# A change to a kernel

A Trainium2 kernel in raw Bass. Each change is traced through the code before it is run; then its result is given, and at the end why.

## The inputs

From the reference program:

~~~python
kernel_name = 'mk_decoder_preln_d1_seqx_r8_5b6403'
~~~

The reference program's inputs, by name, type and shape:

~~~text
x: float32 [32, 128, 128]
ctx_1024: float32 [32, 77, 128]
L0_attn_Wq: float32 [128, 128]
L0_attn_bq: float32 [128]
L0_attn_Wk: float32 [128, 128]
L0_attn_bk: float32 [128]
L0_attn_Wv: float32 [128, 128]
L0_attn_bv: float32 [128]
L0_attn_Wp: float32 [128, 128]
L0_attn_bp: float32 [128]
L0_xattn_Wq: float32 [128, 128]
L0_xattn_bq: float32 [128]
L0_xattn_Wk: float32 [128, 128]
L0_xattn_bk: float32 [128]
L0_xattn_Wv: float32 [128, 128]
L0_xattn_bv: float32 [128]
L0_xattn_Wo: float32 [128, 128]
L0_xattn_bo: float32 [128]
L0_ffn_Wg: float32 [128, 8]
L0_ffn_bg: float32 [8]
L0_ffn_W1: float32 [8, 128, 512]
L0_ffn_b1: float32 [8, 512]
L0_ffn_W2: float32 [8, 512, 128]
L0_ffn_b2: float32 [8, 128]
L0_ffn_gamma: float32 [128]
L0_ffn_beta: float32 [128]
~~~

## The kernel

This version passes the check below. Parts that the changes do not touch are left out, as marked.

~~~python
import concourse.bass as bass
from concourse import mybir
from contextlib import ExitStack
F32 = mybir.dt.float32
F16 = mybir.dt.float16
BF16 = mybir.dt.bfloat16
I32 = mybir.dt.int32
U32 = mybir.dt.uint32
ALU = mybir.AluOpType
ACT = mybir.ActivationFunctionType
AX = mybir.AxisListType
P = 128
SEQS, L, D, LC = 32, 128, 128, 77
H, HD = 16, 8
GS = 4
NG = SEQS // GS
TOK = GS * L
CTOK = GS * LC
NJ, NB = 4, 4
VW = 32
VG = 16
SCALE = 1.0 / 8.0 ** 0.5
EPS = 1e-5
E, HID = 8, 512
NTOK = SEQS * L
TOPK = 2
HC = HID // P
REGION = NTOK + P
ROUND = 8
NT = -(-((NTOK * TOPK) // P + E - 1) // ROUND) * ROUND
# ... lines 31 to 39 stand in the diff
class Step:
    def __init__(self, at, slot, cross):
        self.at, self.slot, self.cross = at, slot, cross
        self.seq = slot - LAG if cross else slot
        self.group, self.i = self.seq // GS, self.seq % GS
        self.keys = LC if cross else L
def steps_of():
    out = []
    for slot in range(SLOTS):
# ... lines 49 to 53 left out
STEPS = steps_of()
NS = len(STEPS)
SELF_STEP = {st.seq: st.at for st in STEPS if not st.cross}
CROSS_STEP = {st.seq: st.at for st in STEPS if st.cross}
def plan():
    items, jobs = {}, {}
    def put(step, turn, name, g):
        items.setdefault((step, turn), []).append((name, g))
    def job(step, what, g):
        jobs.setdefault((step, what), []).append(g)
    for g in range(NG):
# ... lines 65 to 107 stand in the diff
    return ITEMS.get((st.at, j), [])
def jobs_at(step, what):
    return JOBS.get((step, what), [])
FIRST_ITEMS = [(name, g) for g in range(2) for name in ("xnt", "q", "rq", "k", "rk", "v")]
STEP_ITEMS = [it for st in STEPS for j in range(NJ) for it in items_at(st, j)]
TAIL_ITEMS = [(name, NG - 1) for name in ("x3t", "log", "pos")]
ITEM_NO = {it: n for n, it in enumerate(FIRST_ITEMS + STEP_ITEMS + TAIL_ITEMS)}
def item(name, g):
    n = ITEM_NO[(name, g)]
    return n % 2, n // 2 + 1
def decoder_layer(nc, x, ctx_t, w_self, b_self, bp, w_cross, b_cross, bo, wg, bg, w1, b1, w2, b2,
# ... lines 119 to 121 left out
    with stack:
        def sb(name, shape, dt=F32):
            return stack.enter_context(nc.sbuf_tensor(name, shape, dt))
        def pb(name, shape, dt=F32):
            return stack.enter_context(nc.psum_tensor(name, shape, dt))
        def sem(name):
            return stack.enter_context(nc.semaphore(name))
        x_rows = x.rearrange("(g i) l d -> l g i d", i=GS)
        out_rows = out.rearrange("s l d -> l s d")
        routed = nc.dram_tensor("routed", (SPARE + P, PAYW), F32, kind="Internal").ap()
        expert_out = nc.dram_tensor("expert_out", (YROWS + P, D), F32, kind="Internal").ap()
        def parts_in_dram(name, width):
            return nc.dram_tensor(name, (2, P, width), F16, kind="Internal").ap()
        q_parts, k_parts = parts_in_dram("q_parts", TOK), parts_in_dram("k_parts", TOK)
        q2_parts, k2_parts = parts_in_dram("q2_parts", TOK), parts_in_dram("k2_parts", CTOK)
# ... lines 137 to 146 left out
        onesr = sb("onesr", [P, NB, P], BF16)
        idf = sb("idf", [P, P])
# ... lines 149 to 156 stand in the diff
        ebaser, iota8 = etab[:, 0, :], etab[:, 1, :]
# ... lines 158 to 171 stand in the diff
        rpart = sb("rpart", [P, 2, 2, TOK], F16)
        qs = sb("qs", [P, 2, NB, TOK], F16)
        ks = sb("ks", [P, 2, NB, TOK], F16)
        va = sb("va", [P, 2, GS * H * VW + VG])
# ... lines 176 to 184 stand in the diff
        rs2 = sb("rs2", [P, 1])
        xn2 = sb("xn2", [P, 2 * GS, D])
        x2t = sb("x2t", [P, TOK])
        q2part = sb("q2part", [P, 2, TOK], F16)
        q2s = sb("q2s", [P, 2, NB, TOK], F16)
# ... lines 190 to 193 left out
        rden = sb("rden", [P, H])
# ... lines 195 to 202 stand in the diff
        lg = sb("lg", [P, GS, E])
        top = sb("top", [P, GS, 8])
        topi = sb("topi", [P, GS, 8], U32)
        topf = sb("topf", [P, GS, TOPK])
        hot = sb("hot", [P, GS, TOPK, E])
        hotb = sb("hotb", [P, GS, E], BF16)
        gap = sb("gap", [P, GS])
        gexp = sb("gexp", [P, GS])
        gden = sb("gden", [P, GS])
        minus1 = sb("minus1", [P, GS])
        seen = sb("seen", [P, E])
        seenb = sb("seenb", [P, E], BF16)
        gsum = sb("gsum", [P, 2, E])
        slot = sb("slot", [P, GS, E])
        picked = sb("picked", [P, GS, TOPK, E])
        destf = sb("destf", [P, GS, TOPK])
        dest = sb("dest", [P, GS, TOPK], I32)
# ... lines 220 to 253 left out
        S = [pb(f"S{i}", [P, 512]) for i in range(2)]
        ST = [pb(f"ST{i}", [P, 512]) for i in range(2)]
        AV = pb("AV", [P, 512])
        SM = pb("SM", [P, 512])
        W = [pb(f"W{i}", [P, 512]) for i in range(2)]
        SUM = (S[0], S[1], ST[0], ST[1])
        SUMS = AV[:, 0:2 * L]
        PROJ, MAXT, TURNED, ROWS = SM[:, 0:D], SM[:, 0:64].bitcast(BF16), SM[:, 0:2 * L], SM[:, 0:L]
        s_ready = sem("s_ready")
        s_first = sem("s_first")
# ... lines 264 to 275 stand in the diff
        s_nmt = sem("s_nmt")
# ... lines 277 to 280 left out
        s_proj = sem("s_proj")
        s_res = sem("s_res")
# ... lines 283 to 290 left out
        s_raw1 = sem("s_raw1")
# ... lines 292 to 303 left out
        s_xn1 = sem("s_xn1")
        s_parts = sem("s_parts")
        s_x1 = sem("s_x1")
        s_xn2 = sem("s_xn2")
        s_gap = sem("s_gap")
        s_gexp = sem("s_gexp")
        s_keep = [sem(f"s_keep{i}") for i in range(2)]
# ... lines 311 to 321 stand in the diff
        s_out = sem("s_out")
        s_park = {name: sem(f"s_park_{name}") for name in ("q", "k", "q2", "k2")}
        s_rep = {name: sem(f"s_rep_{name}") for name in ("q", "k", "q2", "k2")}
        WARM = 16
# ... lines 326 to 329 left out
        def scat_count(g):
            return 16 * (GS * TOPK * (g + 1) + 1)
# ... lines 332 to 378 left out
        CONSTS = (
            (idb[:, :], ident_bf), (wraw2, w_cross[:, 0:2, :]), (wcross[:, :, :], w_cross[:, 2:4, :]),
            (bcross[:, :], b_cross), (bprow, bp.partition_broadcast(P)), (borow, bo.partition_broadcast(P)),
        ) + tuple((bqk2[32 * b:32 * b + 32, :], by_row(b_cross, 3, b)) for b in range(NB)) + tuple(
            (onesr[32 * j:32 * j + 32, :, :], ones_rows[32 * j:32 * j + 32, j, :, :]) for j in range(NJ))
        LATER = (
            (upperb[:, :], upper), (etab[:, :, :], ebase), (wgs[:, :], wg), (rowid[:, :, :], row_id),
            (bgrow[:, :], bg.partition_broadcast(P)), (b1s[:, :], b1),
# ... lines 387 to 393 stand in the diff
            sp.dma_start(xin[:, 0, :, :], x_rows[:, 0, :, :]).then_inc(s_x[0], 16)
            for dst, src in FIRST:
                sp.dma_start(dst, src).then_inc(s_first, 16)
# ... lines 397 to 410 stand in the diff
                sp.dma_start(ctxb[:, :], ctx_t[:, g * CTOK:(g + 1) * CTOK]).then_inc(s_ctx, 16)
# ... lines 412 to 414 left out
            def spread(name, dram, rows, g, first, last):
                sp.wait_ge(s_park[name], 16 * (g + 1))
                if g >= 2:
                    for k in range(2):
                        sp.wait_ge(s_st[k], NJ // 2 * (last[(g - 2) * GS + GS - 1] + 1))
                for c in range(4):
                    h = c // 2 if first else c % 2
                    sp.dma_start(rows[c::4, :, :], dram[h].rearrange("(b i) n -> i b n", b=NB)).then_inc(s_rep[name], 16)
            def park_q(g):
                sp.wait_ge(s_parts, 2 * g + 1)
                park("q", q_parts, rpart[:, 0, :, :], g)
            def park_k(g):
                sp.wait_ge(s_parts, 2 * g + 2)
                park("k", k_parts, rpart[:, 1, :, :], g)
            def spread_q(g):
# ... lines 430 to 442 stand in the diff
                at = slice(g * GS * D, (g + 1) * GS * D)
                sp.dma_start(xn3all[:, at].rearrange("p (i d) -> p i d", d=D), pay[:, g % 2, :, 0, 0:D]).then_inc(s_keep[g % 2], 16)
            for g in range(2):
                park_q(g)
                park_k(g)
                spread_q(g)
                spread_k(g)
# ... lines 450 to 476 stand in the diff
                    weights(n - 20)
            sp.wait_ge(s_scat, 16)
            sp.dma_start(routed[SPARE:SPARE + P, :], filler[:, :]).then_inc(s_fill, 16)
            sp.wait_ge(s_cnti, 1)
            for e in range(E):
                c = sp.value_load(countsi[0:1, e:e + 1], min_val=0, max_val=NTOK)
                sp.dma_start(routed[bass.ds(c + e * REGION, P), :], filler[:, :]).then_inc(s_fill, 16)
            sp.wait_ge(s_fill, 16 * (E + 1))
            sp.wait_ge(s_scat, scat_count(NG - 1))
            sp.wait_ge(s_tab, 1)
            def load(m, c):
                row = sp.value_load(tab[0:1, 1, bass.ds(m * ROUND + c, 1)], min_val=0, max_val=SPARE)
                sp.dma_start(xr[:, c, :], routed[bass.ds(row, P), :]).then_inc(s_xr[c], 16)
# ... lines 490 to 510 left out
        def _(pe):
            mm = nc.tensor.matmul
# ... lines 513 to 515 left out
            def heads_of(st, j, b):
                rows = slice(32 * j, 32 * j + 32)
# ... lines 518 to 524 left out
            def score(st, p, b):
                q, k = heads_of(st, row_tile(p), b)
                ins = mm(S[p % 2][:, b * st.keys:(b + 1) * st.keys], q, k, start=True, stop=True)
# ... lines 528 to 536 left out
            def shifted(st, m, beside):
# ... lines 538 to 544 left out
                def part(j, b):
                    rows = slice(32 * j, 32 * j + 32)
                    return rows, ST[j % 2][0:st.keys, b * L:(b + 1) * L]
                pair = (2 * m, 2 * m + 1)
                for b in range(NB):
                    for j in pair:
                        rows, o = part(j, b)
# ... lines 552 to 554 left out
                    for j in pair:
                        rows, o = part(j, b)
                        q, k = heads_of(st, j, b)
                        ins = mm(o, k, q, start=False, stop=True)
# ... lines 559 to 562 left out
            def values(st, m):
# ... lines 564 to 577 left out
            def maxima_turned(st):
                pe.wait_ge(s_max, NJ * st.at + NJ)
                if st.at >= 3:
                    pe.wait_ge(s_res, st.at - 2)
                tr(MAXT, nmp[:, st.at % 2, :, :].rearrange("p j c -> p (j c)"), idb[:, :]).then_inc(s_maxt, 1)
            def sums_turned(st):
# ... lines 584 to 586 left out
                else:
                    pe.wait_ge(s_res, st.at)
# ... lines 589 to 593 left out
                tr(ROWS, onorm[:, :, :].rearrange("p h c -> p (h c)"), idf[:, :]).then_inc(s_rows, 1)
# ... lines 595 to 601 stand in the diff
                if c > 1:
                    pe.wait_ge(s_wf[bank], c - 1)
                if name == "xnt":
                    pe.wait_ge(s_xn1, g * GS + GS)
                    for i in range(GS):
                        last = tr(w[:, i * L:(i + 1) * L], xn1[:, i, :], idf[:, :])
# ... lines 608 to 655 left out
            def dense(n, bank):
                some = onesr[:, :, :].rearrange("p b c -> p (b c)")
                for _ in range(n):
                    mm(bank, idb[:, :], some[:, 0:bank.shape[1]], start=True, stop=True)
# ... lines 660 to 685 left out
            pe.wait_ge(s_bvb, 2)
# ... lines 687 to 694 stand in the diff
                if st.at == 0:
# ... lines 696 to 699 left out
            values(STEPS[-1], 1)
# ... lines 701 to 758 left out
        def _(act):
# ... lines 760 to 776 left out
            def rows_out(st):
                act.wait_ge(s_rows, st.at + 1)
                if st.at:
                    act.wait_ge(s_proj, st.at)
                move(onormt[:, :], ROWS, s_onormt)
            def high_part(g, k):
                act.wait_ge(s_sum, 2 * g + k + 1)
                if g:
                    act.wait_ge(s_park["q" if k == 0 else "k"], 16 * g)
                act.activation(rpart[:, k, 0, :], ra[:, k, :], ACT.Copy).then_inc(s_rhi, 1)
            def work(name, g):
                bank, c = item(name, g)
# ... lines 789 to 791 left out
                act.wait_ge(s_w[bank], c)
                if name == "xnt":
                    move(xnt[:, :], w[:, :], s_wf[bank])
                elif name == "v":
                    move(va[:, g % 2, VG:].rearrange("p (n c) -> p n c", c=VW)[:, :, 0:HD],
                         w[:, :].rearrange("p (n c) -> p n c", c=HD), s_wf[bank])
                elif name == "k2":
                    if g:
                        act.wait_ge(s_park["k2"], 16 * g)
# ... lines 801 to 807 stand in the diff
                    move(x2t[:, :], w[:, :], s_wf[bank])
                elif name == "q2":
                    if g:
                        act.wait_ge(s_park["q2"], 16 * g)
                    act.activation(q2part[:, 0, :], w[:, :], ACT.Identity, bias=bqk2[:, 0:1]).then_inc(s_q2hi, 1)
                elif name == "x3t":
                    move(xn3t[:, :], w[:, :], s_wf[bank])
                    act.activation(pay[:, g % 2, :, 1, 0:D], pay[:, g % 2, :, 0, 0:D], ACT.Copy).then_inc(s_copy, 1)
            def gate(g):
                act.wait_ge(s_gap, g + 1)
                act.activation(gexp[:, :], gap[:, :], ACT.Exp).then_inc(s_gexp, 1)
            def step(st):
# ... lines 820 to 826 left out
                if after:
# ... lines 828 to 843 stand in the diff
            act.wait_ge(s_first, 16 * len(FIRST))
# ... lines 845 to 847 left out
            for name, g in FIRST_ITEMS:
                if name == "v":
                    act.wait_ge(s_set, SET_STEPS)
# ... lines 851 to 888 left out
        def _(dve):
            V = nc.vector
            dve.wait_ge(s_ready, 1)
            def bias_rows():
                dve.wait_ge(s_const, 16 * len(CONSTS))
# ... lines 894 to 912 stand in the diff
                if p == 0 and st.at >= 2:
                    dve.wait_ge(s_maxt, st.at - 1)
                V.tensor_reduce(nmp[:, st.at % 2, row_tile(p), 0:NB], S[p % 2][:, 0:NB * st.keys].rearrange("p (b k) -> p b k", b=NB),
                                AX.X, ALU.max, negate=True).then_inc(s_max, 1)
            def norm_rows(st):
# ... lines 918 to 920 left out
                o = TURNED.rearrange("p (h c) -> p h c", c=VG)
                V.reciprocal(rden[:, :], o[:, :, HD:HD + 1].rearrange("p h c -> p (h c)")).then_inc(s_rden, 1)
                dve.wait_ge(s_rden, st.at + 1)
# ... lines 924 to 940 stand in the diff
                dve.wait_ge(s_res, n + 1)
                V.bn_stats(st2[:, n % 2, :], row_of(st)).then_inc(s_raw2, 1)
# ... lines 943 to 945 left out
                V.bn_aggr(mv2[:, n % 2, :], st2[:, n % 2, :]).then_inc(s_x1, 1)
            def work(name, g):
                bank, c = item(name, g)
                w = W[bank]
                w3 = w[:, :].rearrange("p (i l) -> p i l", i=GS)
                if name in ("q", "rq", "k", "rk"):
                    n = ("q", "rq", "k", "rk").index(name)
                    table, to = (sinb, rb) if n % 2 else (cosb, ra)
                    dve.wait_ge(s_w[bank], c)
                    if n % 2 == 0 and g:
                        dve.wait_ge(s_parts, 2 * (g - 1) + n // 2 + 1)
                    V.scalar_tensor_tensor(
                        to[:, n // 2, :].rearrange("p (i l) -> p i l", i=GS), w3, bqk[:, n:n + 1],
                        table[:, :].unsqueeze(1).to_broadcast([P, GS, L]), ALU.add, ALU.mult).then_inc(s_wf[bank], 1)
# ... lines 960 to 976 left out
            def routed_step(g, n, ins, alone=False, wait=True):
                ins.then_inc(s_route, 1)
                if wait and alone:
                    dve.wait_ge(s_route, g * CHOOSE + n)
                elif wait:
                    dve.wait_ge(s_route, g * CHOOSE + n)
            def choose(g, w, bank, c):
                dve.wait_ge(s_w[bank], c)
                V.tensor_tensor(lg[:, :, :], w[:, 0:GS * E].rearrange("p (i e) -> p i e", e=E),
                                bgrow[:, :].unsqueeze(1).to_broadcast([P, GS, E]), ALU.add).then_inc(s_wf[bank], 1)
                dve.wait_ge(s_wf[bank], c)
# ... lines 988 to 991 left out
            def mark(g):
                n = 2 * GS
                dve.wait_ge(s_route, g * CHOOSE + n)
                routed_step(g, n + 1, V.tensor_copy(topf[:, :, :], topi[:, :, 0:TOPK]))
                routed_step(g, n + 2, V.tensor_tensor(
                    hot[:, :, :, :], iota8.unsqueeze(1).unsqueeze(1).to_broadcast([P, GS, TOPK, E]),
# ... lines 998 to 1026 stand in the diff
                    maxima(after, 0)
                    maxima(after, 1)
                if last:
                    residual(last)
                for g in jobs_at(st.at, "mark"):
# ... lines 1032 to 1054 left out
            for name, g in FIRST_ITEMS:
                if (name, g) == ("xnt", 1):
                    statistics(1)
                    normed_group(1)
# ... lines 1059 to 1064 stand in the diff
            for st in STEPS:
                step(st)
# ... lines 1067 to 1070 left out
            residual_statistics(STEPS[-1])
            for name, g in TAIL_ITEMS:
# ... lines 1073 to 1079 stand in the diff
                ins.then_inc(s_tabs, 1)
                nt += 1
                dve.wait_ge(s_tabs, nt)
# ... lines 1083 to 1147 left out
            def chunk_out(n):
# ... lines 1149 to 1156 left out
                V.tensor_tensor(x2all[:, at], xn3all[:, at], x2all[:, at], ALU.add).then_inc(s_fin, 1)
# ... lines 1158 to 1163 left out
        def _(pool):
# ... lines 1165 to 1167 left out
            def set_up():
                G.memset(va[:, :, :], 0.0).then_inc(s_set, 1)
# ... lines 1170 to 1199 stand in the diff
                    pool.wait_ge(s_wf[bank], c)
                G.tensor_tensor(ra[:, k, :], ra[:, k, :], rb[:, k, :], ALU.add).then_inc(s_sum, 1)
            def low_part(g, k):
                pool.wait_ge(s_rhi, 2 * g + k + 1)
                G.tensor_tensor(rpart[:, k, 1, :], ra[:, k, :], rpart[:, k, 0, :], ALU.subtract).then_inc(s_parts, 1)
            def norm_instance(st):
                n = st.at
                mean, var = mv2[:, n % 2, 0:1], mv2[:, n % 2, 1:2]
                pool.wait_ge(s_x1, n + 1)
                G.tensor_scalar(ve2[:, :], var, EPS, None, ALU.add).then_inc(s_nrm2, 1)
                pool.wait_ge(s_nrm2, 2 * n + 1)
# ... lines 1211 to 1219 stand in the diff
                        if g == 0:
                            pool.wait_ge(s_none, 4)
                        if g >= 2:
                            pool.wait_ge(s_scat, scat_count(g - 2))
# ... lines 1224 to 1290 stand in the diff
                turned(0, k)
                low_part(0, k)
            norm_group(1)
# ... lines 1294 to 1312 stand in the diff
            pool.wait_ge(s_fill, 16 * (E + 1))
            for n in range(CHUNKS):
                r = x2all[:, n * FC * D:(n + 1) * FC * D].rearrange("p (s d) -> p s d", d=D)
                G.tensor_tensor(r, r, betar[:, :].unsqueeze(1).to_broadcast([P, FC, D]), ALU.add).then_inc(s_xb, 1)
            def turn(m, c, has):
                if has(0):
# ... lines 1319 to 1322 left out
                    pool.indirect_dma_start(
                        out=expert_out,
                        out_offset=bass.IndirectOffsetOnAxis(ap=xr[:, c % ROUND, D + 1:D + 2].bitcast(U32), axis=0),
                        in_=yw[:, c % 4, :], in_offset=None, bounds_check=YROWS - 1, oob_is_err=False).then_inc(s_sc[c % 4], 16)
            expert_turns(pool, turn)
            def inverse_deviations(n):
                at = slice(n * FC, (n + 1) * FC)
                pool.wait_ge(s_nmean, n + 1)
                G.tensor_scalar(rsf[:, 1, at], mvf[:, at, 1], EPS, None, ALU.add).then_inc(s_rsf, 1)
                pool.wait_ge(s_rsf, 2 * n + 1)
                G.tensor_tensor(rsf[:, 0, at], rsf[:, 1, at], halff[:, at], ALU.pow).then_inc(s_rsf, 1)
# ... lines 1334 to 1344 left out
def layout(inputs):
# ... lines 1346 to 1379 left out
    rows = np.zeros((P, NJ, NB, P), bf16)
# ... lines 1381 to 1405 left out
~~~

## The check

Each version is built for the chip and then run in the instruction-level simulator with its race detector on. The run must end, and the outputs must be finite and agree with the reference within bounds. A version can fail by a data race, a semaphore race, a deadlock, NaN or inf, wrong values, a read of memory that it has not written, or a refusal by the build. The simulator fills memory that was never written with NaN and refuses most reads of bytes that still belong to an earlier tile.

## Change 1, to the kernel above

~~~diff
--- before.py
+++ after.py
@@ -31,9 +31,10 @@
 PAYW = D + 2
 SPARE = E * REGION
 YROWS = TOPK * NTOK
-LAG = 10
+LAG = 12
 AHEAD = 2
-RING = 12
+RING = 14
+XB = 4
 SLOTS = SEQS + LAG
 NORM = 3
 LATE = 55
@@ -65,43 +66,52 @@
         own = SELF_STEP[g * GS + GS - 1]
         if g >= 2:
             free = SELF_STEP[(g - 2) * GS + GS - 1]
-            job(free - 3, "statistics", g)
-            job(free - 2, "normed", g)
-            put(free - 1, 2, "xnt", g)
-            for j, name in enumerate(("q", "rq", "k", "rk")):
-                put(free, j, name, g)
-            job(free, "turned", g)
-            job(free + 1, "halved", g)
-            put(free + 1, 3, "v", g)
-            job(free + 3, "add_bias", g)
-        turned = own + NORM
+            made = free if g >= 4 else free - 3
+            xnt = made - 1 if g >= 4 else made
+            if g >= 3:
+                job(xnt - 3, "statistics", g)
+                job(xnt - 2, "normed", g)
+            put(xnt, 1 if g >= 4 else 0, "xnt", g)
+            for k, names in enumerate((("q", "rq"), ("k", "rk"))):
+                put(made + k, 1, names[0], g)
+                put(made + k, 3, names[1], g)
+                job(made + k, "sum", (g, k))
+                job(made + k + 1, "high", (g, k))
+                job(made + k + 2, "low", (g, k))
+                job(made + k + 2, ("park_q", "park_k")[k], g)
+            job(max(free, made + 3), "spread", g)
+            put(free + 3 if g >= 4 else free + 2, 3, "v", g)
+        if g + 4 < NG:
+            job(own + 2, "load_x", g + 4)
+        need = CROSS_STEP[g * GS] - AHEAD
         free = CROSS_STEP[(g - 2) * GS + GS - 1] + 1 if g >= 2 else 0
-        asked = max(turned + 1, free)
-        keys = asked if g >= 2 else turned - 2
-        put(turned, 2, "x2t", g)
-        put(asked, 0, "q2", g)
-        put(keys, 2, "k2", g)
-        put(keys + 1, 2, "v2", g)
-        job(asked, "rows_q2", g)
-        job(keys, "rows_k2", g)
-        job(keys + 1, "load_ctx", g + 1)
+        asked, keys = min(own + 6, need - 3), min(own + 10, need - 3) if g else 3
+        values = min(own + 11, need - 1) if g else 5
+        put(own + 4, 1, "x2t", g)
+        put(asked, 1, "q2", g)
+        put(keys, 2 if keys == asked else 1, "k2", g)
+        put(values, 1, "v2", g)
+        job(asked, "park_q2", g)
+        job(keys, "park_k2", g)
+        job(max(asked, free), "spread_q2", g)
+        job(max(keys, free), "spread_k2", g)
+        job(values, "load_ctx", g + 1)
         last = CROSS_STEP[g * GS + GS - 1]
-        chosen = last + NORM
+        job(last + NORM, "keep", g)
         if last >= LATE:
-            put(chosen, 0, "x3t", g)
-            put(chosen, 2, "log", g)
-            chosen += 1
+            put(last + 3, 0, "x3t", g)
+            put(last + 3, 2, "log", g)
+            chosen = last + 4
         else:
-            put(chosen, 3, "x3t", g)
-            put(chosen + 1, 1, "log", g)
-            chosen += 2
-        job(last + NORM, "keep", g)
+            put(last + 4, 1, "x3t", g)
+            put(last + 5, 3, "log", g)
+            chosen = last + 6
         if chosen < NS:
             job(chosen, "mark", g)
-            put(chosen, 1, "pos", g)
-            job(chosen, "place", g)
-            job(chosen + 1, "scatter", g)
-            job(chosen + 2, "scatter", g)
+            put(chosen, 3, "pos", g)
+            job(chosen, "count", g)
+            for i in range(GS):
+                job(chosen + 1 + i // 2 if g >= NG - 4 else chosen + 2 + i, "scatter", (g, i))
     return items, jobs
 ITEMS, JOBS = plan()
 def items_at(st, j):
@@ -149,8 +159,8 @@
         idb = sb("idb", [P, P], BF16)
         upperb = sb("upperb", [P, P], BF16)
         onesb = sb("onesb", [P, P], BF16)
-        cself = sb("cself", [P, D])
-        ccross = sb("ccross", [P, D])
+        c3 = sb("c3", [P, 2, D], BF16)
+        three_ones = sb("three_ones", [P, P], BF16)
         wgs = sb("wgs", [P, E])
         bgrow = sb("bgrow", [P, E])
         etab = sb("etab", [P, 2, E])
@@ -158,14 +168,13 @@
         rowid = sb("rowid", [P, SEQS, TOPK], I32)
         half = sb("half", [P, GS])
         free_mark = sb("free_mark", [P, 1])
-        xin = sb("xin", [P, 2, GS, D])
+        xin = sb("xin", [P, XB, GS, D])
         ctxb = sb("ctxb", [P, CTOK])
         st1 = sb("st1", [P, GS, 6])
         mv1 = sb("mv1", [P, GS, 2])
         rs1 = sb("rs1", [P, GS])
         ve1 = sb("ve1", [P, GS])
         xn1 = sb("xn1", [P, GS, D])
-        xc = sb("xc", [P, 2, GS, D])
         xnt = sb("xnt", [P, TOK])
         ra = sb("ra", [P, 2, TOK])
         rb = sb("rb", [P, 2, TOK])
@@ -176,9 +185,7 @@
         k2part = sb("k2part", [P, 2, CTOK], F16)
         k2s = sb("k2s", [P, 2, NB, CTOK], F16)
         va2 = sb("va2", [P, 2, GS * H * VW + VG])
-        X1S = 2
-        x1 = sb("x1", [P, X1S, D])
-        x1c = sb("x1c", [P, RING, D])
+        x1 = sb("x1", [P, RING, D])
         st2 = sb("st2", [P, 2, 6])
         mv2 = sb("mv2", [P, 2, 2])
         ve2 = sb("ve2", [P, 1])
@@ -195,8 +202,9 @@
         onorm = sb("onorm", [P, H, HD])
         onormt = sb("onormt", [P, L])
         x2all = sb("x2all", [P, SEQS * D])
-        raw = x2all[:, 0:10 * D].rearrange("p (k d) -> p k d", d=D)
+        raw = x2all[:, 0:12 * D].rearrange("p (k d) -> p k d", d=D)
         wraw, wraw2, bprow, borow, bvb = raw[:, 0:4, :], raw[:, 4:6, :], raw[:, 6, :], raw[:, 7, :], raw[:, 8:10, :]
+        cfull = raw[:, 10:12, :]
         xn3all = sb("xn3all", [P, SEQS * D])
         xn3t = sb("xn3t", [P, TOK])
         pay = sb("pay", [P, 2, GS, TOPK, PAYW])
@@ -264,12 +272,11 @@
         s_const = sem("s_const")
         s_later = sem("s_later")
         s_set2 = sem("s_set2")
-        s_x = [sem(f"s_xin{i}") for i in range(2)]
+        s_x = [sem(f"s_xin{i}") for i in range(XB)]
         s_ctx = sem("s_ctx")
         s_set = sem("s_set")
         s_perm = sem("s_perm")
         s_cb = sem("s_cb")
-        s_xfree = sem("s_xfree")
         s_S = [sem(f"s_S{i}") for i in range(2)]
         s_max = sem("s_max")
         s_maxt = sem("s_maxt")
@@ -311,11 +318,10 @@
         s_edges = sem("s_edges")
         s_pay = sem("s_pay")
         s_rowid = sem("s_rowid")
+        s_counted = sem("s_counted")
         s_place = sem("s_place")
-        s_last = sem("s_last")
         s_seen = sem("s_seen")
         s_copy = sem("s_copy")
-        s_x1c = sem("s_x1c")
         s_none = sem("s_none")
         s_hot = sem("s_hot")
         s_scat = sem("s_scat")
@@ -387,7 +393,8 @@
             (b2row[:, :], b2.rearrange("e d -> (e d)").partition_broadcast(P)),
             (gammar[:, :], gamma.partition_broadcast(P)), (betar[:, :], beta.partition_broadcast(P)),
         )
-        SET_STEPS = 5
+        SET_STEPS = 9
+        C3 = 9
         block = stack.enter_context(nc.Block())
         @block.sync
         def _(sp):
@@ -397,14 +404,16 @@
             sp.dma_start(xin[:, 1, :, :], x_rows[:, 1, :, :]).then_inc(s_x[1], 16)
             for dst, src in CONSTS:
                 sp.dma_start(dst, src).then_inc(s_const, 16)
+            for g in (2, 3):
+                sp.dma_start(xin[:, g, :, :], x_rows[:, g, :, :]).then_inc(s_x[g], 16)
             def weights(e):
                 at = slice(e * HID, (e + 1) * HID)
                 sp.dma_start(w1s[:, at], w1[e, :, :]).then_inc(s_wts, 16)
                 sp.dma_start(w2s[:, at].rearrange("p (c d) -> p c d", d=D),
                              w2[e, :, :].rearrange("(c p) d -> p c d", p=P)).then_inc(s_wts, 16)
             def load_x(g):
-                sp.wait_ge(s_xfree, g - 1)
-                sp.dma_start(xin[:, g % 2, :, :], x_rows[:, g, :, :]).then_inc(s_x[g % 2], 16)
+                sp.wait_ge(s_res, SELF_STEP[(g - XB) * GS + GS - 1] + 1)
+                sp.dma_start(xin[:, g % XB, :, :], x_rows[:, g, :, :]).then_inc(s_x[g % XB], 16)
             def load_ctx(g):
                 bank, c = item("v2", g - 1)
                 sp.wait_ge(s_w[bank], c)
@@ -430,13 +439,15 @@
                 spread("q", q_parts, qs[:, g % 2, :, :], g, True, SELF_STEP)
             def spread_k(g):
                 spread("k", k_parts, ks[:, g % 2, :, :], g, False, SELF_STEP)
-            def rows_q2(g):
+            def park_q2(g):
                 sp.wait_ge(s_q2lo, g + 1)
                 park("q2", q2_parts, q2part[:, :, :], g)
-                spread("q2", q2_parts, q2s[:, g % 2, :, :], g, True, CROSS_STEP)
-            def rows_k2(g):
+            def park_k2(g):
                 sp.wait_ge(s_k2lo, g + 1)
                 park("k2", k2_parts, k2part[:, :, :], g)
+            def spread_q2(g):
+                spread("q2", q2_parts, q2s[:, g % 2, :, :], g, True, CROSS_STEP)
+            def spread_k2(g):
                 spread("k2", k2_parts, k2s[:, g % 2, :, :], g, False, CROSS_STEP)
             def keep(g):
                 sp.wait_ge(s_xn2, CROSS_STEP[g * GS + GS - 1] + 1)
@@ -450,27 +461,29 @@
                 if g == 0:
                     sp.dma_start(ctxb[:, :], ctx_t[:, 0:CTOK]).then_inc(s_ctx, 16)
                     sp.dma_start(edges[:, :], tile_edge).then_inc(s_edges, 16)
-            for g in range(2, 4):
-                load_x(g)
             for dst, src in LATER:
                 sp.dma_start(dst, src).then_inc(s_later, 16)
             for n in range(NS + NORM):
-                for g in jobs_at(n, "turned"):
+                for g in jobs_at(n, "park_q"):
                     park_q(g)
-                for g in jobs_at(n, "halved"):
+                for g in jobs_at(n, "park_k"):
                     park_k(g)
+                for g in jobs_at(n, "park_q2"):
+                    park_q2(g)
+                for g in jobs_at(n, "park_k2"):
+                    park_k2(g)
+                for g in jobs_at(n, "spread"):
                     spread_q(g)
                     spread_k(g)
-                for g in jobs_at(n, "rows_q2"):
-                    rows_q2(g)
-                for g in jobs_at(n, "rows_k2"):
-                    rows_k2(g)
+                for g in jobs_at(n, "spread_q2"):
+                    spread_q2(g)
+                for g in jobs_at(n, "spread_k2"):
+                    spread_k2(g)
                 for g in jobs_at(n, "load_ctx"):
                     if g < NG:
                         load_ctx(g)
-                for g in jobs_at(n, "add_bias"):
-                    if g + 2 < NG:
-                        load_x(g + 2)
+                for g in jobs_at(n, "load_x"):
+                    load_x(g)
                 for g in jobs_at(n, "keep"):
                     keep(g)
                 if 20 <= n < 20 + E:
@@ -595,7 +608,10 @@
             def projected(st):
                 pe.wait_ge(s_onormt, st.at + 1)
                 w = wcross[:, 1, :] if st.cross else wself[:, 1, :]
-                mm(PROJ, onormt[:, :], w, start=True, stop=True).then_inc(s_proj, 1)
+                if st.at == 0:
+                    pe.wait_ge(s_cb, C3)
+                mm(PROJ, onormt[:, :], w, start=True, stop=False)
+                mm(PROJ, three_ones[0:96, :], c3[0:96, int(st.cross), :], start=False, stop=True).then_inc(s_proj, 1)
             def work(name, g):
                 bank, c = item(name, g)
                 w = W[bank]
@@ -687,8 +703,8 @@
             mm(S[0][:, 0:D], bvb[:, 0, :], wself[:, 1, :], start=True, stop=True).then_inc(s_cbp, 1)
             mm(S[1][:, 0:D], bvb[:, 1, :], wcross[:, 1, :], start=True, stop=True).then_inc(s_cbp, 1)
             pe.wait_ge(s_set, SET_STEPS)
+            dense(WARM, ST[0][:, :])
             pe.wait_ge(s_cb, 2)
-            dense(WARM, ST[0][:, :])
             for st in STEPS[0:AHEAD]:
                 for m in range(2):
                     scores(st, m)
@@ -801,7 +817,7 @@
                     act.activation(k2part[:, 0, :], w[:, 0:CTOK], ACT.Identity, bias=bqk2[:, 1:2]).then_inc(s_k2hi, 1)
                 elif name == "v2":
                     if g == 0:
-                        act.wait_ge(s_set2, 2)
+                        act.wait_ge(s_set2, 4)
                     move(va2[0:LC, g % 2, VG:].rearrange("p (n c) -> p n c", c=VW)[:, :, 0:HD],
                          w[0:LC, :].rearrange("p (n c) -> p n c", c=HD), s_wf[bank])
                 elif name == "x2t":
@@ -828,16 +844,14 @@
                     maxima_out(after)
                 background(st, 0)
                 background(st, 1)
-                for g in jobs_at(st.at, "halved"):
-                    high_part(g, 1)
                 exps(st, 2)
                 exps(st, 3)
                 for g in jobs_at(st.at, "mark"):
                     gate(g)
+                for g, k in jobs_at(st.at, "high"):
+                    high_part(g, k)
                 background(st, 2)
                 background(st, 3)
-                for g in jobs_at(st.at, "turned"):
-                    high_part(g, 0)
             def background(st, j):
                 for name, g in items_at(st, j):
                     work(name, g)
@@ -894,19 +908,34 @@
                 V.tensor_scalar(bvb[:, 0, :], idf[:, :], 0.0, bself[:, 4:5], ALU.mult, ALU.add).then_inc(s_bvb, 1)
                 V.tensor_scalar(bvb[:, 1, :], idf[:, :], 0.0, bcross[:, 2:3], ALU.mult, ALU.add).then_inc(s_bvb, 1)
                 dve.wait_ge(s_cbp, 2)
-                V.tensor_tensor(cself[:, :], S[0][:, 0:D], bprow, ALU.add).then_inc(s_cb, 1)
-                V.tensor_tensor(ccross[:, :], S[1][:, 0:D], borow, ALU.add).then_inc(s_cb, 1)
+                n = 0
+                def did(ins):
+                    nonlocal n
+                    n += 1
+                    ins.then_inc(s_cb, 1)
+                    dve.wait_ge(s_cb, n)
+                V.tensor_tensor(cfull[:, 0, :], S[0][:, 0:D], bprow, ALU.add).then_inc(s_cb, 1)
+                V.tensor_tensor(cfull[:, 1, :], S[1][:, 0:D], borow, ALU.add).then_inc(s_cb, 1)
+                n = 2
+                dve.wait_ge(s_cb, 2)
+                did(V.tensor_copy(c3[:, :, :], cfull))
+                for rows in (slice(32, 64), slice(64, 96)):
+                    for quarter in range(rows.start // 32, 3):
+                        part = slice(32 * quarter, 32 * quarter + 32)
+                        did(V.tensor_tensor(cfull[part], cfull[part], c3[part, :, :], ALU.subtract))
+                        did(V.tensor_copy(c3[part, :, :], cfull[part]))
+                assert n == C3
             def statistics(g):
-                dve.wait_ge(s_x[g % 2], (g // 2) * 16 + 16)
+                dve.wait_ge(s_x[g % XB], (g // XB) * 16 + 16)
                 for i in range(GS):
-                    V.bn_stats(st1[:, i, :], xin[:, g % 2, i, :]).then_inc(s_raw1, 1)
+                    V.bn_stats(st1[:, i, :], xin[:, g % XB, i, :]).then_inc(s_raw1, 1)
                 dve.wait_ge(s_raw1, g * GS + GS)
                 for i in range(GS):
                     V.bn_aggr(mv1[:, i, :], st1[:, i, :]).then_inc(s_st1, 1)
             def normed_group(g):
                 dve.wait_ge(s_nrm1, g * 2 + 2)
                 for i in range(GS):
-                    V.tensor_scalar(xn1[:, i, :], xin[:, g % 2, i, :], mv1[:, i, 0:1], rs1[:, i:i + 1],
+                    V.tensor_scalar(xn1[:, i, :], xin[:, g % XB, i, :], mv1[:, i, 0:1], rs1[:, i:i + 1],
                                     ALU.subtract, ALU.mult).then_inc(s_xn1, 1)
             def maxima(st, p):
                 dve.wait_ge(s_S[p % 2], NJ // 2 * st.at + p // 2 + 1)
@@ -924,17 +953,14 @@
                 V.tensor_tensor(onorm[:, :, :], o[:, :, 0:HD],
                                 rden[:, :].unsqueeze(2).to_broadcast([P, H, HD]), ALU.mult).then_inc(s_onorm, 1)
             def row_of(st):
-                return x2all[:, st.seq * D:(st.seq + 1) * D] if st.cross else x1[:, st.seq % X1S, :]
+                return x2all[:, st.seq * D:(st.seq + 1) * D] if st.cross else x1[:, st.seq % RING, :]
             def residual(st):
                 dve.wait_ge(s_proj, st.at + 1)
                 if st.cross:
-                    dve.wait_ge(s_x1c, st.seq + 1)
-                    more = x1c[:, st.seq % RING, :]
+                    dve.wait_ge(s_res, SELF_STEP[st.seq] + 1)
+                    more = x1[:, st.seq % RING, :]
                 else:
-                    dve.wait_ge(s_xfree, st.group + 1)
-                    if st.seq >= X1S:
-                        dve.wait_ge(s_x1c, st.seq - X1S + 1)
-                    more = xc[:, st.group % 2, st.i, :]
+                    more = xin[:, st.group % XB, st.i, :]
                 V.tensor_tensor(row_of(st), PROJ, more, ALU.add).then_inc(s_res, 1)
             def residual_statistics(st):
                 n = st.at
@@ -998,29 +1024,30 @@
                     topf[:, :, :].unsqueeze(3).to_broadcast([P, GS, TOPK, E]), ALU.is_equal))
                 V.tensor_tensor(hotb[:, :, :], hot[:, :, 0, :], hot[:, :, 1, :], ALU.add).then_inc(s_hot, 1)
                 V.tensor_tensor(gap[:, :], top[:, :, 1], top[:, :, 0], ALU.subtract).then_inc(s_gap, 1)
+            PLACE = 4
             def place(g, w, bank, c):
+                n = PLACE * g
+                def did(ins):
+                    nonlocal n
+                    n += 1
+                    ins.then_inc(s_place, 1)
+                    dve.wait_ge(s_place, n)
+                own = pay[:, g % 2, :, :, :]
+                dve.wait_ge(s_gexp, g + 1)
+                did(V.tensor_scalar(gden[:, :], gexp[:, :], 1.0, None, ALU.add))
+                did(V.reciprocal(own[:, :, 0, D], gden[:, :]))
+                V.tensor_tensor(own[:, :, 1, D], gexp[:, :], own[:, :, 0, D], ALU.mult).then_inc(s_rowid, 1)
+                V.tensor_copy(own[:, :, :, D + 1].bitcast(I32), rowid[:, g * GS:(g + 1) * GS, :]).then_inc(s_rowid, 1)
                 dve.wait_ge(s_w[bank], c)
                 V.tensor_tensor(slot[:, :, :], w[:, 0:GS * E].rearrange("p (i e) -> p i e", e=E),
                                 ebaser.unsqueeze(1).to_broadcast([P, GS, E]), ALU.add).then_inc(s_wf[bank], 1)
-                V.tensor_copy(pay[:, g % 2, :, :, D + 1].bitcast(I32), rowid[:, g * GS:(g + 1) * GS, :]).then_inc(s_rowid, 1)
-            def place_last():
-                n = 0
-                def did(ins):
-                    nonlocal n
-                    n += 1
-                    ins.then_inc(s_last, 1)
-                    dve.wait_ge(s_last, n)
-                bank, c = item("pos", NG - 1)
                 dve.wait_ge(s_wf[bank], c)
                 did(V.tensor_tensor(picked[:, :, :, :], hot[:, :, :, :],
                                     slot[:, :, :].unsqueeze(2).to_broadcast([P, GS, TOPK, E]), ALU.mult))
                 did(V.tensor_reduce(destf[:, :, :], picked[:, :, :, :], AX.X, ALU.add))
-                dve.wait_ge(s_scat, scat_count(NG - 2))
-                V.tensor_copy(dest[:, :, :], destf[:, :, :])
-                dve.wait_ge(s_gexp, NG)
-                did(V.tensor_scalar(gden[:, :], gexp[:, :], 1.0, None, ALU.add))
-                did(V.reciprocal(pay[:, (NG - 1) % 2, :, 0, D], gden[:, :]))
-                V.tensor_tensor(pay[:, (NG - 1) % 2, :, 1, D], gexp[:, :], pay[:, (NG - 1) % 2, :, 0, D], ALU.mult).then_inc(s_pay, 1)
+                if g:
+                    dve.wait_ge(s_scat, scat_count(g - 1))
+                V.tensor_copy(dest[:, :, :], destf[:, :, :]).then_inc(s_pay, 1)
             def step(st):
                 after, before, last = near(st, AHEAD), near(st, -1), near(st, -2)
                 if after:
@@ -1059,6 +1086,8 @@
                 work(name, g)
             bias_rows()
             dve.wait_ge(s_set, SET_STEPS)
+            statistics(2)
+            normed_group(2)
             for st in STEPS[0:AHEAD]:
                 for p in range(NJ):
                     maxima(st, p)
@@ -1073,7 +1102,6 @@
                 if name == "pos":
                     mark(g)
                 work(name, g)
-            place_last()
             nt = 0
             def did(ins):
                 nonlocal nt
@@ -1170,30 +1198,29 @@
                 G.memset(minus1[:, :], -1.0).then_inc(s_set, 1)
                 G.memset(halff[:, :], -0.5).then_inc(s_set, 1)
                 G.memset(nmp[:, :, :, :], 0.0).then_inc(s_set, 1)
-                pool.wait_ge(s_set, 4)
+                G.memset(three_ones[:, :], 0.0).then_inc(s_set, 1)
+                pool.wait_ge(s_set, 5)
+                for k in range(3):
+                    G.memset(three_ones[32 * k:32 * k + 1, :], 1.0).then_inc(s_set, 1)
+                    pool.wait_ge(s_set, 6 + k)
                 G.memset(va[:, :, VG:].rearrange("p r (n c) -> p r n c", c=VW)[:, :, :, HD], 1.0).then_inc(s_set, 1)
             def set_up_later():
                 pool.dma_start(filler[:, :], fill).then_inc(s_scat, 16)
                 G.memset(onesb[:, :], 1.0).then_inc(s_none, 1)
+                G.memset(seen[:, :], 0.0).then_inc(s_none, 1)
                 G.memset(seenb[:, :], 0.0).then_inc(s_none, 1)
-                G.memset(seen[:, :], 0.0).then_inc(s_none, 1)
                 G.memset(pay[:, :, :, :, :], 0.0).then_inc(s_none, 1)
-                G.memset(va2[:, :, :], 0.0).then_inc(s_set2, 1)
                 pool.wait_ge(s_none, 4)
-                pool.wait_ge(s_set2, 1)
-                G.memset(va2[:, :, VG:].rearrange("p r (n c) -> p r n c", c=VW)[:, :, :, HD], 1.0).then_inc(s_set2, 1)
                 G.tensor_copy(seenb[:, :], seen[:, :]).then_inc(s_seen, 1)
+            def set_up_values(k):
+                G.memset(va2[:, k, :], 0.0).then_inc(s_set2, 1)
+                pool.wait_ge(s_set2, 2 * k + 1)
+                G.memset(va2[:, k, VG:].rearrange("p (n c) -> p n c", c=VW)[:, :, HD], 1.0).then_inc(s_set2, 1)
             def norm_group(g):
                 pool.wait_ge(s_st1, g * GS + GS)
                 G.tensor_scalar(ve1[:, :], mv1[:, :, 1], EPS, None, ALU.add).then_inc(s_nrm1, 1)
                 pool.wait_ge(s_nrm1, g * 2 + 1)
                 G.tensor_tensor(rs1[:, :], ve1[:, :], half[:, :], ALU.pow).then_inc(s_nrm1, 1)
-            def add_bias(g):
-                pool.wait_ge(s_xn1, g * GS + GS)
-                if g >= 2:
-                    pool.wait_ge(s_x1, SELF_STEP[(g - 2) * GS + GS - 1] + 1)
-                G.tensor_tensor(xc[:, g % 2, :, :], xin[:, g % 2, :, :], cself[:, :].unsqueeze(1).to_broadcast([P, GS, D]),
-                                ALU.add).then_inc(s_xfree, 1)
             def turned(g, k):
                 for name in (("q", "rq"), ("k", "rk"))[k]:
                     bank, c = item(name, g)
@@ -1211,9 +1238,8 @@
                 G.tensor_tensor(rs2[:, :], ve2[:, :], half[:, 0:1], ALU.pow).then_inc(s_nrm2, 1)
                 pool.wait_ge(s_nrm2, 2 * n + 2)
                 if not st.cross:
-                    G.tensor_scalar(xn2[:, st.seq % (2 * GS), :], x1[:, st.seq % X1S, :], mean, rs2[:, :],
+                    G.tensor_scalar(xn2[:, st.seq % (2 * GS), :], x1[:, st.seq % RING, :], mean, rs2[:, :],
                                     ALU.subtract, ALU.mult).then_inc(s_xn2, 1)
-                    G.tensor_tensor(x1c[:, st.seq % RING, :], x1[:, st.seq % X1S, :], ccross[:, :], ALU.add).then_inc(s_x1c, 1)
                 else:
                     if st.i == 0:
                         g = st.group
@@ -1224,67 +1250,45 @@
                             pool.wait_ge(s_keep[g % 2], 16 * (g // 2))
                     G.tensor_scalar(pay[:, st.group % 2, st.i, 0, 0:D], x2all[:, st.seq * D:(st.seq + 1) * D], mean, rs2[:, :],
                                     ALU.subtract, ALU.mult).then_inc(s_xn2, 1)
-            PLACE = 10
-            def place_tokens(g):
-                n = 0
-                def did(ins):
-                    nonlocal n
-                    n += 1
-                    ins.then_inc(s_place, 1)
-                    pool.wait_ge(s_place, g * PLACE + n)
-                own = pay[:, g % 2, :, :, :]
-                pool.wait_ge(s_gexp, g + 1)
-                did(G.tensor_scalar(gden[:, :], gexp[:, :], 1.0, None, ALU.add))
-                did(G.tensor_tensor(own[:, :, 0, D], gden[:, :], minus1[:, :], ALU.pow))
-                did(G.tensor_tensor(own[:, :, 1, D], gexp[:, :], own[:, :, 0, D], ALU.mult))
+            def count(g):
                 bank, c = item("pos", g)
                 pool.wait_ge(s_wf[bank], c)
-                pool.wait_ge(s_rowid, g + 1)
+                G.tensor_tensor(gsum[:, :, :], hotb[:, 0:2, :], hotb[:, 2:4, :], ALU.add).then_inc(s_counted, 1)
+                for k in range(2):
+                    pool.wait_ge(s_counted, 3 * g + k + 1)
+                    G.tensor_tensor(seen[:, :], seen[:, :], gsum[:, k, :], ALU.add).then_inc(s_counted, 1)
+                pool.wait_ge(s_counted, 3 * g + 3)
+                G.tensor_copy(seenb[:, :], seen[:, :]).then_inc(s_seen, 1)
+            def scatter(g, i):
+                pool.wait_ge(s_pay, g + 1)
+                pool.wait_ge(s_rowid, 2 * g + 2)
                 pool.wait_ge(s_copy, g + 1)
-                did(G.tensor_tensor(gsum[:, :, :], hotb[:, 0:2, :], hotb[:, 2:4, :], ALU.add))
-                did(G.tensor_tensor(seen[:, :], seen[:, :], gsum[:, 0, :], ALU.add))
-                did(G.tensor_tensor(seen[:, :], seen[:, :], gsum[:, 1, :], ALU.add))
-                G.tensor_copy(seenb[:, :], seen[:, :]).then_inc(s_seen, 1)
-                did(G.tensor_tensor(picked[:, :, :, :], hot[:, :, :, :],
-                                    slot[:, :, :].unsqueeze(2).to_broadcast([P, GS, TOPK, E]), ALU.mult))
-                did(G.tensor_tensor(picked[:, :, :, 0:4], picked[:, :, :, 0:4], picked[:, :, :, 4:8], ALU.add))
-                did(G.tensor_tensor(picked[:, :, :, 0:2], picked[:, :, :, 0:2], picked[:, :, :, 2:4], ALU.add))
-                did(G.tensor_tensor(destf[:, :, :], picked[:, :, :, 0], picked[:, :, :, 1], ALU.add))
-                if g:
-                    pool.wait_ge(s_scat, scat_count(g - 1))
-                G.tensor_copy(dest[:, :, :], destf[:, :, :]).then_inc(s_pay, 1)
-                assert n == PLACE
-            def scatter(g, some):
-                pool.wait_ge(s_pay, g + 1)
-                for i in some:
-                    for k in range(TOPK):
-                        pool.indirect_dma_start(
-                            out=routed, out_offset=bass.IndirectOffsetOnAxis(ap=dest[:, i, k:k + 1].bitcast(U32), axis=0),
-                            in_=pay[:, g % 2, i, k, :], in_offset=None, bounds_check=SPARE - 1, oob_is_err=False).then_inc(s_scat, 16)
+                for k in range(TOPK):
+                    pool.indirect_dma_start(
+                        out=routed, out_offset=bass.IndirectOffsetOnAxis(ap=dest[:, i, k:k + 1].bitcast(U32), axis=0),
+                        in_=pay[:, g % 2, i, k, :], in_offset=None, bounds_check=SPARE - 1, oob_is_err=False).then_inc(s_scat, 16)
             def step(st):
                 n = st.at
                 for g in jobs_at(n, "normed"):
                     norm_group(g)
                 if n < LATE and near(st, -NORM):
                     norm_instance(near(st, -NORM))
-                for g in jobs_at(n, "halved"):
-                    low_part(g, 1)
-                for g in jobs_at(n, "add_bias"):
-                    add_bias(g)
-                for g in jobs_at(n, "turned"):
-                    turned(g, 0)
-                    low_part(g, 0)
-                    turned(g, 1)
-                for g in jobs_at(n, "place"):
-                    place_tokens(g)
-                for g in jobs_at(n, "scatter"):
-                    scatter(g, (0, 1) if g not in begun else (2, 3))
-                    begun.add(g)
+                for g, k in jobs_at(n, "low"):
+                    low_part(g, k)
+                for g, i in jobs_at(n, "scatter"):
+                    scatter(g, i)
+                if n in (1, 2):
+                    set_up_values(n - 1)
+                if n == 3:
+                    set_up_later()
+                for g, k in jobs_at(n, "sum"):
+                    turned(g, k)
+                for g in jobs_at(n, "count"):
+                    count(g)
                 if n >= LATE:
                     if n == LATE:
                         norm_instance(near(st, -NORM))
                     norm_instance(near(st, -2))
-            begun = set()
             set_up()
             norm_group(0)
             for k in range(2):
@@ -1294,19 +1298,17 @@
             for k in range(2):
                 turned(1, k)
                 low_part(1, k)
-            pool.wait_ge(s_cb, 2)
-            for g in range(2):
-                add_bias(g)
-            set_up_later()
+            norm_group(2)
             for st in STEPS:
                 step(st)
-            scatter(NG - 2, (0,))
+            scatter(NG - 2, 0)
             norm_instance(STEPS[-2])
-            scatter(NG - 2, (1, 2))
+            scatter(NG - 2, 1)
+            scatter(NG - 2, 2)
             norm_instance(STEPS[-1])
-            scatter(NG - 2, (3,))
-            pool.wait_ge(s_copy, NG)
-            scatter(NG - 1, range(GS))
+            scatter(NG - 2, 3)
+            for i in range(GS):
+                scatter(NG - 1, i)
             pool.wait_ge(s_x1, NS)
             for k in range(2):
                 pool.wait_ge(s_keep[k], 16 * NG // 2)
~~~

### Trace

1. Hunks in order.
 - Constants: `LAG` 12, `RING` 14, new `XB` 4; `SLOTS` becomes 44.
 - `plan()`: new steps and turns for xnt, q, rq, k, rk, v, x2t, q2, k2, v2, x3t, log and pos; jobs split into sum, high, low, park, spread, count and scatter.
 - Buffers: `cself`, `ccross`, `xc`, `x1c` go; `c3`, `three_ones` come; `xin` has 4 slots, `x1` has 14; `cfull` aliases `x2all`.
 - Semaphores: `s_xfree`, `s_last`, `s_x1c` go; `s_counted` and two more `s_xin` come.
 - SP: xin 2 and 3 loaded at start; `load_x` waits on `s_res`; park and spread split.
 - PE: `projected` adds a bf16 matmul for the bias; `dense` moves above the `s_cb` wait.
 - ACT: `s_set2` 4; the `high` job.
 - DVE: `c3` made; xin indexed by `XB`; `place` takes over the token placing; group 2 statistics at start.
 - Pool: `set_up` grows to 9; `set_up_values`, `count`, per-instance `scatter`.

2. Space and semaphores. `x1` plus `x1c` was 2·512 + 12·512 = 7168 bytes; `x1` is now 14·512 = 7168. `xin` grows 4096 while `xc` gives back 4096. `c3` (512) and `three_ones` (256) replace 1024 bytes. Three semaphores leave and three arrive. Space closes.

3. `c3`. Do the split rows hold what the matmul needs? Every row of `cfull` is equal, since `bvb` is constant along its free axis and `bprow` and `borow` are broadcasts. The copy is increment 3. Pass one treats quarters 1 and 2 (4 increments), pass two treats quarter 2 (2 increments): total 9 = `C3`. Partitions 0, 32 and 64 then hold high, middle and low parts, and `three_ones` selects exactly those rows. `pe.wait_ge(s_cb, C3)` orders the first use. The first matmul has start=True and the second start=False, so by the Trainium skill's PSUM page the second adds where the first set the bits. `cfull` lies in rows 10 and 11 of `x2all`, which are first overwritten by cross residuals of sequences 10 and 11, long after. Closed.

4. Set-up counts. va, minus1, halff, nmp and three_ones make 5; three row memsets make 8; the va ones make 9 = `SET_STEPS`. `set_up_values` gives 2 + 2 = 4, at pool steps 1 and 2; v2(0) at step 5 waits for 4. `set_up_later` at step 3 precedes the first cross norm, which waits `s_none` 4. Closed.

5. xin and x1. `load_x(4)` at step 5 waits `s_res` ≥ SELF_STEP[3]+1 = 4, so statistics, norm and residual reads of group 0, all earlier on DVE, are done. Group 4 statistics wait for 32 on `s_x[0]`. x1 slot s%14 is rewritten by self s at slot s; cross s−14 ran at slot s−2, and its residual is awaited in `residual_statistics`. Closed.

6. Placing. `PLACE` 4 matches gden, reciprocal, picked and destf. `dest` is written after `scat_count(g - 1)`. Could that hang late? CROSS_STEP[19] is 50 or 51, depending on the order inside a slot (left out), so group 4 is chosen at 56 or 57. Group 5's last cross step is 55, so it is chosen at 59. Taking 57, group 4 scatters at 58 and 59. At pool step 59 `scatter` stands before `count(5)`, so DVE's wait can be met. Group 6, chosen at 63, leaves its scatters to the explicit tail calls; group 7 is placed in the DVE tail. Is `hotb` safe from the next mark? `count(5)` at pool 59 precedes the norm of group 6's last instance, which feeds x3t(6), log(6) and mark(6). Closed.

7. The self schedule, with numbers. Slots below 12 hold only self steps, since cross sequence slot − LAG is negative, so SELF_STEP[3] = 3, SELF_STEP[7] = 7 and SELF_STEP[11] = 11. From `made = free if g >= 4 else free - 3`:
 - g=2: free 3, made 0; xnt step 0 turn 0, q 0/1, rq 0/3, k 1/1, rk 1/3; v at `free + 2` = step 5 turn 3.
 - g=3: free 7, made 4; xnt step 4 turn 0, q 4/1, rq 4/3, k 5/1, rk 5/3; v step 9 turn 3.
 - g=4: free 11, made 11; xnt step 10 turn 1, q 11/1, k 12/1; v step 14.

8. Question: does xnt of one group stay until that group's last projection? `xnt = sb("xnt", [P, TOK])` has a single slot, and ACT's `move(xnt[:, :], w[:, :], s_wf[bank])` replaces all of it. Groups 0 and 1 run xnt, q, rq, k, rk, v in `FIRST_ITEMS`; v also projects the normed tokens, contracting over D, which needs them transposed. PE's v lines are left out, but xnt is the only transposed normed self input in the printed code.
 For groups 2 and 3 the order is xnt(2) 0/0, q to rk(2) in steps 0 and 1, then xnt(3) 4/0, q(3) 4/1, rq(3) 4/3, k(3) 5/1, then v(2) and rk(3) at 5/3. So v(2) reads `xnt` after xnt(3) has replaced it.
 In the old plan xnt(3) stood at free−1 = 6 and v(2) at free+1 = 4, so the read came first.

9. Is it a race instead? `ITEM_NO` fixes the same order for all engines. PE must have the copied xnt(3) before q(3), which precedes v(2) on PE, so the read is ordered behind the write. It is initialised and finite. Nor does a wait depend on the content, so nothing hangs.

10. Other group pairs. v(3) at step 9 precedes xnt(4) at 10. v(4) at 14 precedes xnt(5), at 17 or 18. v(5) at 21 or 22 precedes xnt(6), at 25 or 26. Only group 2 is hit. v(1) is done in the start-up list, before xnt(2).

11. Effect. `va[:, 0, ...]` for sequences 8 to 11 holds the values of sequences 12 to 15. Their attention sums mix other sequences' rows, so x1, the cross stage, the routing and four output sequences are off by the size of the attention term.

12. Remaining places. `xn1`: normed(3) at DVE step 2 follows DVE's wait for q(2) at step 0, which PE issues after the transposes of xnt(2). `ra` waits on `s_parts`. x2t(0) to x2t(3) at 7, 11, 15 and 22 or 23 follow the previous q2 at 8, 13 and 17. `ctxb`: k2 precedes v2 in every group, and `load_ctx` waits on v2. For group 7, q2 and k2 both at 55 or so use turns 1 and 2, before its first cross scores at 58. None of these fails.

13. Weighing. One fault remains and it is certain on every schedule: v(2) at step 5 uses the `xnt` that xnt(3) wrote at step 4. It is ordered and finite, so the forecast is a run that ends with wrong values for sequences 8 to 11. The residual doubt is PE's unprinted v lines.

Verdict before the run: it gives wrong values (chance of passing: 6 in 100).

### Result

The version deadlocked.

~~~text
DeadlockException: Deadlock detected!
simulate(): machine quiescent with 9 timeline(s) still parked — deadlock:
  Core 0: PL waits for an instruction of its own.
  The program has branches, so an instruction said to be still to come may never run.
  Core 0: PL is stuck at I-14341 (EventSemaphore, just before kernel.py:1251): s_scat (Sem165) is 592 and must be >= 656. PL I-14348 (DMACopy, kernel.py:1267) would add 16, but comes 4 instructions after this wait, on the same engine; 27 more instructions would add to it.
  Core 0: ACT is stuck at I-9682 (Activation, kernel.py:779): s_maxt (Sem116) is 61 and must be >= 62. PE I-6891 (Matmult, kernel.py:595) would add 1, but PE is stuck at it; 2 more instructions would add to it.
  Core 0: PE is stuck at I-6891 (Matmult, kernel.py:595): s_res (Sem123) is 58 and must be >= 59. DVE I-12548 (TensorTensor, kernel.py:964) would add 1, but comes 5 instructions after I-12540, where DVE is stuck; 5 more instructions would add to it.
  Core 0: SP is stuck at I-446 (DMACopy, kernel.py:455): s_xn2 (Sem151) is 56 and must be >= 60. PL I-14342 (TensorScalarPtr, kernel.py:1251) would add 1, but comes 1 instruction after I-14341, where PL is stuck; 7 more instructions would add to it.
  Core 0: DVE is stuck at I-12540 (TensorCopy, kernel.py:1050): s_scat (Sem165) is 592 and must be >= 656. PL I-14348 (DMACopy, kernel.py
~~~

## Trying a fix

Pool's line is the root: `s_scat` is 592 = 16·37, the filler plus 36 scatters, while `scat_count(4)` is 656. `s_xn2` at 56 makes the stuck norm step 56, sequence 24, run at Pool step 58. CROSS_STEP[19] is 51, so `chosen` is 57; the new scatter line puts (4, 2) and (4, 3) at step 59, behind that norm. DVE's place(5) wants the same 656; PE, ACT and SP follow; DVE's line is cut. All four must precede the norm; step 58 already awaits `s_pay`, so it serves without moving the marks. Groups 0 to 3 and 5 finish in time. Separately, step 8's `xnt` overwrite likely survives: v(2) moves to 4/3, xnt(3) to 5/0.

~~~diff
--- before.py
+++ after.py
@@ -67,5 +67,5 @@
         if g >= 2:
             free = SELF_STEP[(g - 2) * GS + GS - 1]
-            made = free if g >= 4 else free - 3
+            made = free - {2: 3, 3: 2}.get(g, 0)
             xnt = made - 1 if g >= 4 else made
             if g >= 3:
@@ -81,5 +81,5 @@
                 job(made + k + 2, ("park_q", "park_k")[k], g)
             job(max(free, made + 3), "spread", g)
-            put(free + 3 if g >= 4 else free + 2, 3, "v", g)
+            put(free + 3 if g >= 4 else free + 1, 3, "v", g)
         if g + 4 < NG:
             job(own + 2, "load_x", g + 4)
@@ -112,5 +112,6 @@
             job(chosen, "count", g)
             for i in range(GS):
-                job(chosen + 1 + i // 2 if g >= NG - 4 else chosen + 2 + i, "scatter", (g, i))
+                late = i // 2 if last >= LATE else 0
+                job(chosen + 1 + late if g >= NG - 4 else chosen + 2 + i, "scatter", (g, i))
     return items, jobs
 ITEMS, JOBS = plan()
~~~

Pool issues all of group 4 at step 58 before waiting for 656, so the norm and place(5) can go on. Groups 2 and 3 use v at free + 1, as the old plan did, and xnt(3) follows v(2). Group 3's spread moves to step 8, still before its scores at step 10. Space and counts stay. The risk is item order and bank parity in left-out lines, or a tail fault that the deadlock hid. Chance of passing: 82 in 100.

The patched version passed the check.

The run confirms that the patched version ends with values within bounds; it was not run on a chip. Scattering all of group 4 at step 58 cures the hang, giving up its spread over two steps. The `made` and `v` edits take back part of the new timing: xnt(3) one step later, v(2) and v(3) one earlier. Their need rests on PE's left-out v lines, and no run tested any edit alone.

## Why change 1 failed

An engine cannot pass a wait when an increment that the wait needs comes after it in that engine's own stream; the rule comes from the code and the message, and a chip would hang too. Before the change, `LAG = 10` put group 4's last cross step at 49 and its scatters at 55 and 56, ahead of the same norm. For `xnt`, the rule is that the last read of a single buffer must be finished before the next write to it, and here the order of the items in the plan decides that.

The trace in hindsight. Step 6 failed. It had the right numbers, "Taking 57, group 4 scatters at 58 and 59", but tested only "DVE's wait" in `place`. Its conclusion that this wait can be met was false, because Pool stops at step 58 and never reaches the scatters of step 59. The other wait on that count, `pool.wait_ge(s_scat, scat_count(g - 2))` in `norm_instance`, is printed in the kernel above, in lines that the change leaves as they were, and was never set against those steps. Of step 6's two candidates only 57 hangs: with 56 the scatters end in time.

Step 9's "nothing hangs" holds for the `xnt` overwrite alone, not for the version. Step 13 was wrong that one fault remains and that the run ends.

Step 8's ordering, xnt(3) at step 4 before v(2) at step 5, is right by the plan and likely a second fault; the failing run stopped before any values were compared. The patched version does not have that order, so its pass does not show what the overwrite would have done.

To carry over. When a schedule moves work to later steps, list every wait on the semaphore that work raises, including those on the same engine, and compare each wait's position in the stream with that of its last needed increment.
